# A change to a kernel

A Trainium2 kernel in raw Bass. Each change is traced through the code before it is run; then its result is given, and at the end why.

## The inputs

From the reference program:

~~~python
kernel_name = 'mk_sandwich_d1_jaxref_r4_b61a87'
_drawn_inputs = setup_inputs
def setup_inputs(seed: int=0):
    np.random.seed(seed)
    _w = jnp.asarray
    def _L0_attn_setup():
        import jax, jax.numpy as jnp
        import numpy as np
        N_IN = 256
        KSIZE = 31
        PAD_L = 30
        HEADS = 16
        key = jax.random.key(seed)
        k1, k2 = jax.random.split(key)
        B, T, C = (2, 512, N_IN)
        x = jax.random.normal(k1, (B, T, C), dtype=jnp.float32)
        w_lin = jax.random.normal(k2, (HEADS * KSIZE, C), dtype=jnp.float32) * (1.0 / np.sqrt(C))
        return {'x': x, 'w_lin': w_lin}
    _L0_attn_in = _L0_attn_setup()
    def _L0_ffn_setup():
        import jax, jax.numpy as jnp
        import numpy as np
        HIDDEN = 256
        MOE_FF = 128
        SHARED_FF = 704
        NUM_EXPERTS = 16
        TOP_K = 2
        NORM_TOPK = True
        key = jax.random.key(seed)
        ks = jax.random.split(key, 8)
        s = 0.02
        return {'layer_input': jax.random.normal(ks[0], (1, 512, HIDDEN), dtype=jnp.float32), 'gate_w': jax.random.normal(ks[1], (NUM_EXPERTS, HIDDEN), dtype=jnp.float32) * s, 'w_gate_up': jax.random.normal(ks[2], (NUM_EXPERTS, HIDDEN, 2 * MOE_FF), dtype=jnp.float32) * s, 'w_down': jax.random.normal(ks[3], (NUM_EXPERTS, MOE_FF, HIDDEN), dtype=jnp.float32) * s, 'shared_w_gate': jax.random.normal(ks[4], (SHARED_FF, HIDDEN), dtype=jnp.float32) * s, 'shared_w_up': jax.random.normal(ks[5], (SHARED_FF, HIDDEN), dtype=jnp.float32) * s, 'shared_w_down': jax.random.normal(ks[6], (HIDDEN, SHARED_FF), dtype=jnp.float32) * s, 'shared_gate_w': jax.random.normal(ks[7], (1, HIDDEN), dtype=jnp.float32) * s}
    _L0_ffn_in = _L0_ffn_setup()
    _d = {'L0_attn_x': _L0_attn_in['x'], 'L0_attn_w_lin': _L0_attn_in['w_lin'], 'L0_ffn_gate_w': _L0_ffn_in['gate_w'], 'L0_ffn_w_gate_up': _L0_ffn_in['w_gate_up'], 'L0_ffn_w_down': _L0_ffn_in['w_down'], 'L0_ffn_shared_w_gate': _L0_ffn_in['shared_w_gate'], 'L0_ffn_shared_w_up': _L0_ffn_in['shared_w_up'], 'L0_ffn_shared_w_down': _L0_ffn_in['shared_w_down'], 'L0_ffn_shared_gate_w': _L0_ffn_in['shared_gate_w']}
    _x0 = _d['L0_attn_x']
    _d['L0_attn_x'] = jax.random.normal(jax.random.fold_in(jax.random.key(seed), 1), (4, 2048, 256), dtype=_x0.dtype)
    del _x0
    return _d
def setup_inputs(seed=0):
    import zlib
    import numpy as np
    out = dict(_drawn_inputs(seed))
    spreads = {}
    factors = {}
    for name, (base, spread) in spreads.items():
        noise = np.random.default_rng([zlib.crc32(name.encode()), seed]).standard_normal(out[name].shape)
        drawn = base * np.exp(spread * noise) if base else spread * noise
        out[name] = jnp.asarray(drawn.astype(out[name].dtype))
    for name, factor in factors.items():
        out[name] = (out[name] * factor).astype(out[name].dtype)
    return out
~~~

## The kernel

This version passes the check below. Parts that the changes do not touch are left out, as marked.

~~~python
from contextlib import ExitStack
import concourse.bass as bass
from concourse import mybir
F32 = mybir.dt.float32
F32R = mybir.dt.float32r
BF16 = mybir.dt.bfloat16
U32 = mybir.dt.uint32
I32 = mybir.dt.int32
ALU = mybir.AluOpType
ACT = mybir.ActivationFunctionType
AX = mybir.AxisListType
P = 128
BATCH, SEQ, C = 4, 2048, 256
T = BATCH * SEQ
HEADS, KS, HC = 16, 31, 16
CC = C // P
J = 32
HALVES = 2
NB = T // J // HALVES
NBB = SEQ // J
HS, NG = 4, 4
SLOT_C = C // HS
MW = SLOT_C + HC
CB = 8
NCH = NB // CB
NT = T // P
FF, E, MF = 704, 16, 128
FT = 6
FL = FF - (FT - 1) * P
GW = 18
TOPK = 2
NBLK = T * TOPK // P + E - 1
SLOTS = (NBLK + 1) * P
NBK = NBLK + 1
# ... lines 35 to 38 left out
def build_program(nc, x, wd, gw, wsh, wdn, we, out):
    first_d = nc.dram_tensor("first_stores", [8, P, 4], F32).ap()
    xn_d = nc.dram_tensor("xn_scratch", [BATCH, NBB + 1, J, C], F32).ap()
    yn_d = nc.dram_tensor("yn_scratch", [NT, P, C], F32).ap()
    ynt_d = nc.dram_tensor("ynt_scratch", [NT, P, CC, P], F32).ap()
    x2_d = nc.dram_tensor("x2_scratch", [NT, P, C], F32).ap()
    sh_d = nc.dram_tensor("shared_scratch", [4 * FIRST, P, C], F32).ap()
    yg_d = nc.dram_tensor("expert_rows", [SLOTS, C], F32).ap()
    with ExitStack() as ctx:
        def sb(name, shape, dt=F32):
            return ctx.enter_context(nc.sbuf_tensor(name, shape, dt))
        ident = sb("ident", [P, P])
        ones = sb("ones", [P, P])
# ... lines 52 to 62 stand in the diff
        low = Area(ctx, nc, "low_parts", 4 * (CC * 2 * FF + FT * C))
        split = [sb("gh", [P, CC, 2 * FF], F32R), low.put("gl", [P, CC, 2 * FF], F32R, 0),
                 sb("dh", [P, FT, C], F32R), low.put("dl", [P, FT, C], F32R, 4 * CC * 2 * FF)]
        raw = low.put("graw", [P, CC, 2 * FF], F32, 0), low.put("draw", [P, FT, C], F32, 4 * CC * 2 * FF)
        sems = {n: ctx.enter_context(nc.semaphore("sh_" + n)) for n in Shared.SEMS}
        rows = Area(ctx, nc, "rows", 3 * 8192)
# ... lines 69 to 75 stand in the diff
        so = sb("so", [P, 4, C])
        s_kept = ctx.enter_context(nc.semaphore("kept"))
        x_full = ctx.enter_context(nc.semaphore("e_x_full"))
        yo_out = [ctx.enter_context(nc.semaphore(f"e_yo_out{k}")) for k in range(8)]
        xg_in = [ctx.enter_context(nc.semaphore(f"e_xg_in{k}")) for k in range(8)]
        with ExitStack() as inner:
            parts = Area(inner, nc, "expert_parts", 2 * E * 3 * C * 4)
            eh = parts.put("eh", [P, E, 3 * C], F32R, 0)
            el = parts.put("el", [P, E, 3 * C], F32R, E * 3 * C * 4)
            xg = inner.enter_context(nc.sbuf_tensor("xg", [P, 4, C], F32))
            block = ctx.enter_context(nc.Block())
            leave_last = route_and_share(nc, block, sh, sems, we, split, parts, eh, el, xg, xg_in, turned, ynt_d, yn_d, logits, slots, share, shgate, ids,
                            block_expert, ident, ones, top, so, s_kept, sh_d, x_full, pb)
            experts(nc, block, sh, leave_last, sems, eh, el, xg, xg_in, x_full, yo, yo_out, s_kept, ids, first_d, yn_d, yg_d, ident, ones, block_expert, pb)
        shared_and_combine(nc, block, sh, yo_out, sems, split, turned, ynt_d, x2_d, yg_d, s_kept, sh_d, neg_half, eps, slots, share, shgate, out, pb)
class Area:
    def __init__(self, ctx, nc, name, size):
        self.nc, self.start = nc, -(-nc.sbuf_base // 32) * 32
        ctx.enter_context(nc.sbuf_tensor(name, [P, size // 4 + 8], F32))
    def put(self, name, shape, dt, at):
        return self.nc.alloc_sbuf_tensor_at(name, shape, dt, offset=self.start + at)
# ... lines 97 to 99 left out
        self.nc, self.logits, self.s_step, self.steps = nc, logits, s_step, 0
        self.iota = sb("iota_i", [P, E], I32)
        self.rev = sb("rev", [P, E])
        self.best = sb("best", [P, TOPK, NT])
        self.which = sb("which", [P, TOPK, NT])
    def done(self, ve, ins):
        self.steps += 1
        ins.then_inc(self.s_step, 1)
        ve.wait_ge(self.s_step, self.steps)
# ... lines 109 to 125 left out
def skewed(eng, count, *work):
# ... lines 127 to 133 left out
    for i in range(-lead, lag):
        step(i, i % 2)
    with eng.Fori(0, turns) as k:
        for u in range(U):
# ... lines 138 to 144 stand in the diff
    with ExitStack() as ctx:
        def sb(name, shape, dt=F32):
            return ctx.enter_context(nc.sbuf_tensor(name, shape, dt))
        def sem(name):
            return ctx.enter_context(nc.semaphore(name))
        taps_low = Area(ctx, nc, "taps_low", 4 * CC * 2 * J * HEADS)
        wraw = taps_low.put("wraw", [P, CC, 2 * J, HEADS], F32, 0)
        wl = taps_low.put("wl", [P, CC, 2 * J, HEADS], F32R, 0)
# ... lines 153 to 165 left out
        probs = sb("probs", [P, NB, NG, J])
        xbd = sb("xbd", [P, 2, CB + 1, HS + 1, NG, HC])
        am = sb("am", [P, 2, CB * NG, 2, J])
        mask = sb("mask", [P, 2, J])
        xr = sb("xr", [P, 2, 2, C])
        rs = sb("rs", [P, 2, HEADS])
        av = sb("av", [P, 2, 2, C])
        st2 = sb("st2", [P, 2, 4, 6])
        total2 = sb("total2", [P, 2, 4, 2])
        apart2 = sb("apart2", [P, 2, 4])
# ... lines 176 to 182 stand in the diff
        spare = ew[:].rearrange("p a b g k r -> p (a b g k r)")
        pick = spare[:, 0:top.EARLY * E].rearrange("p (t e) -> p t e", e=E)
        rest = spare[:, top.EARLY * E:2 * top.EARLY * E].rearrange("p (t e) -> p t e", e=E)
        gh, gl, dh, dl = split
        graw, draw = raw
        names = """ve_passed sp_passed w_in0 w_in1 w_hi w_lo zeros consts ident_ok places_ok gw_in padded
            x_in0 x_in1 st_ok sum_ok var_ok dev_ok norm_ok xn_ok xn_out0 xn_out1
# ... lines 190 to 196 stand in the diff
        psx_pair, psl_pair, pse_pair = pb[0], (banks[:, 1:3], banks[:, 3:5]), banks[:, 5:7]
        pso_pair = banks[:, 0:2], banks[:, 2:4]
        pso, psy = (pb[0:2], pb[2:4]), (pb[7][:, 0:C], pb[7][:, C:2 * C])
        xn_rows = xn_d.rearrange("a b j c -> (a b) j c")
# ... lines 201 to 219 left out
        def at(h, i, f):
            if 0 <= i < 16:
                f(h * 16 + i)
        @block.sync
        def _(sp):
# ... lines 225 to 232 left out
            def load_xs(n):
# ... lines 234 to 237 left out
                if n % NCH == 0:
                    for k in range(2):
                        wait_apart(sp, s["sp_passed"], s[f"xn_out{k}"], (n // NCH + 1) * (NPR * 16))
                sp.wait_ge(s["pso_full"], n + 1)
                start = n // NCH * (2 * (NBB + 1)) + n % NCH * CB + n % NCH // (NCH // 2)
                for k in range(HS):
                    sp.dma_start(xbd[32 * k:32 * k + 32, q, :, k].rearrange("p b g r -> p b (g r)"),
                                 xn_rows[bass.ds(start, CB + 1), :, k * SLOT_C:(k + 1) * SLOT_C].rearrange("b j c -> j b c")
                                 ).then_inc(s[f"xs_in{q}"], 16)
            def load_xr(n):
                sp.wait_ge(s["x2_ok"], n * 2 + 2)
# ... lines 249 to 262 stand in the diff
                if h == 0 and i == 0:
                    sp.dma_start(gws[:], gw).then_inc(s["gw_in"], 16)
                    sp.wait_ge(s["zeros"], 1)
                    for a in range(BATCH):
                        sp.dma_start(xn_d[a, 0], av[0:J, 0, 0]).then_inc(s["padded"], 16)
            def product_step(h, i):
# ... lines 269 to 276 stand in the diff
                        sp.wait_ge(s[f"ynt_first{n}"], 32)
                    for n in range(2):
# ... lines 279 to 286 stand in the diff
            nc.gpsimd.memset(neg_half[:], -0.5).then_inc(s["consts"], 1)
            nc.gpsimd.memset(ident[:], 0.0).then_inc(s["consts"], 1)
            po.wait_ge(s["zeros"], 1)
            po.wait_ge(s["consts"], 2)
            nc.gpsimd.affine_select(out=ident[:], in_=ident[:], compare_op=ALU.not_equal, fill=1.0, base=0,
                                    pattern=[[-1, P]], channel_multiplier=1).then_inc(s["ident_ok"], 1)
            def places(i):
# ... lines 294 to 297 left out
                if i == 2:
                    nc.gpsimd.memset(ones[:], 1.0).then_inc(s["consts"], 1)
                    nc.gpsimd.memset(mask[:], 1.0).then_inc(s["consts"], 1)
                    nc.gpsimd.iota(top.iota[:], pattern=[[-1, E]], base=E, channel_multiplier=0).then_inc(s["consts"], 1)
                    nc.gpsimd.memset(eps[:], EPS).then_inc(s["consts"], 1)
                    po.wait_ge(s["consts"], 6)
                    po.wait_ge(s["places_ok"], 2)
                if 3 <= i < 3 + HS:
# ... lines 306 to 309 left out
                    nc.gpsimd.affine_select(out=mask[part, 0], in_=mask[part, 0], compare_op=ALU.is_ge, fill=0.0, base=-2,
                                            pattern=[[-1, J]], channel_multiplier=1).then_inc(s["places_ok"], 1)
                    nc.gpsimd.affine_select(out=mask[part, 1], in_=mask[part, 1], compare_op=ALU.is_ge, fill=0.0, base=0,
                                            pattern=[[1, J]], channel_multiplier=-1).then_inc(s["places_ok"], 1)
                    po.wait_ge(s["places_ok"], 5 + 4 * k)
                    nc.gpsimd.affine_select(out=mask[part, 1], in_=mask[part, 1], compare_op=ALU.is_ge, fill=0.0, base=J - 2,
                                            pattern=[[-1, J]], channel_multiplier=1).then_inc(s["places_ok"], 1)
                    po.wait_ge(s["places_ok"], 6 + 4 * k)
            def scales(n, q, total_, apart_, by, rstd_, shift_, k, lo, hi):
                part = slice(lo, hi)
                nc.gpsimd.tensor_tensor(apart_[:, q, part], apart_[:, q, part], apart_[:, q, part], ALU.mult).then_inc(s[f"var{k}_ok"], 1)
                nc.gpsimd.tensor_scalar(by[:, q, part], total_[:, q, part, 1], -1.0 / 64, 4 * EPS, ALU.mult, ALU.add).then_inc(s[f"var{k}_ok"], 1)
                po.wait_ge(s[f"var{k}_ok"], n * 3 + 2)
                nc.gpsimd.tensor_tensor(by[:, q, part], by[:, q, part], apart_[:, q, part], ALU.add).then_inc(s[f"var{k}_ok"], 1)
                po.wait_ge(s[f"var{k}_ok"], n * 3 + 3)
                nc.gpsimd.tensor_tensor(by[:, q, part], by[:, q, part], neg_half[:, 0:hi - lo], ALU.pow).then_inc(s[f"dev{k}_ok"], 1)
                po.wait_ge(s[f"dev{k}_ok"], n + 1)
                nc.gpsimd.tensor_tensor(rstd_[:, q, part], by[:, q, part], by[:, q, part], ALU.add).then_inc(s[f"norm{k}_ok"], 1)
                nc.gpsimd.tensor_tensor(shift_[:, q, part], total_[:, q, part, 0], by[:, q, part], ALU.mult).then_inc(s[f"norm{k}_ok"], 1)
            def scales1(n):
                po.wait_ge(s["sum_ok"], n * 2 + 2)
                scales(n, n % 2, total, apart, spread_by, rstd, shift, "", 0, 2)
            def scales23(h, i):
                j = h * (NCH + 2) + i
                po.wait_ge(s["sum2_ok"], j * 2 + 2)
                scales(j, i % 2, total2, apart2, spread_by2, rstd2, shift2, 2, 0 if i < NCH else 2, 4 if i >= 2 else 2)
# ... lines 336 to 347 stand in the diff
                    places(i)
                if h == 0 and 9 <= i < 13:
                    part = slice((i - 9) % 2 * FF, (i - 9) % 2 * FF + FF)
                    po.wait_ge(s["g_hi"], i - 8)
                    nc.gpsimd.tensor_tensor(gl[:, (i - 9) // 2, part], graw[:, (i - 9) // 2, part],
                                            gh[:, (i - 9) // 2, part].bitcast(F32), ALU.subtract)
                if h == 0 and 13 <= i < 16:
                    po.wait_ge(s["g_hi"], i - 8)
# ... lines 356 to 361 left out
            po.sem_inc(s["x2_ok"], 4)
            flow(taps_step, product_step)
        @block.vector
        def _(ve):
# ... lines 366 to 391 left out
            def joined(st_, total_, apart_, q, part, ok):
                nc.vector.scalar_tensor_tensor(total_[:, q, part], st_[:, q, part, 1:3], -1.0, st_[:, q, part, 4:6],
                                               ALU.mult, ALU.subtract).then_inc(s[ok], 1)
                nc.vector.tensor_tensor(apart_[:, q, part], st_[:, q, part, 1], st_[:, q, part, 4], ALU.subtract).then_inc(s[ok], 1)
            def joined23(h, i):
                if i < NCH:
                    ve.wait_ge(s["st2_ok"], (h * NCH + i) * 2 + 2)
                if i >= 2:
                    ve.wait_ge(s["st3_ok"], (h * NCH + i - 2) * 2 + 2)
                joined(st2, total2, apart2, i % 2, slice(0 if i < NCH else 2, 4 if i >= 2 else 2), "sum2_ok")
            def masked(n):
                h, i, q = n // NCH, n % NCH, n % 2
                if i == 0:
                    ve.wait_ge(s["probs_ok"], (h + 1) * J)
# ... lines 406 to 416 stand in the diff
                den = pso_pair[q][:, :, 0:NG * MW].rearrange("p t (g w) -> p t g w", g=NG)[:, :, :, SLOT_C:SLOT_C + HS]
                ve.wait_ge(s["pso_full"], n + 3)
                nc.vector.reciprocal(rs[:].rearrange("p t (k g) -> p t g k", g=NG), den).then_inc(s["rs_ok"], 1)
                ve.wait_ge(s["rs_ok"], n + 1)
                for t in range(2):
                    pv = pso[q][t][:, 0:NG * MW].rearrange("p (g w) -> p g w", g=NG)
                    nc.vector.tensor_tensor(
                        av[:, q, t].rearrange("p (k g r) -> p g k r", k=HS, g=NG),
                        pv[:, :, 0:SLOT_C].rearrange("p g (k r) -> p g k r", k=HS),
                        rs[:, t].rearrange("p (k g) -> p g k", g=NG)[:, :, :, None].to_broadcast([P, NG, HS, HC]),
                        ALU.mult).then_inc(s["av_ok"], 1)
                for t in range(2):
                    ve.wait_ge(s["av_ok"], n * 2 + t + 5)
                    nc.vector.bn_stats(st2[:, q, t], av[:, q, t]).then_inc(s["st2_ok"], 1)
            def moments3(n):
# ... lines 432 to 438 stand in the diff
                at(h, i + 3, moments)
                if h == 0 and i == -2:
                    for c in range(CC):
                        ve.wait_ge(s["w_hi"], c + 1)
                        nc.vector.tensor_tensor(wl[:, c], wraw[:, c], wh[:, c].bitcast(F32), ALU.subtract).then_inc(s["w_lo"], 1)
            def product_step(h, i):
# ... lines 445 to 449 left out
                if h == 1 and i == NCH + 1:
                    split_low(nc, ve, sems, *turned, 0)
            flow(taps_step, product_step)
            top.done(ve, nc.vector.tensor_copy(top.rev[:], top.iota[:]))
            ve.wait_ge(s["lg_ok"], top.EARLY + 2)
            top.find(ve, 0, top.EARLY, pick, rest)
        @block.scalar
        def _(act):
# ... lines 458 to 465 left out
            def normal(n):
# ... lines 467 to 470 left out
                for u in range(2):
                    nc.scalar.activation(xn[:, q, u], xt[:, q, u], ACT.Identity,
                                         scale=rstd[:, q, u:u + 1], bias=shift[:, q, u:u + 1]).then_inc(s["xn_ok"], 1)
            def high(n):
                act.wait_ge(s["psx_full"], n * 2 + 2)
                nc.scalar.activation(xth[:, n % 2].rearrange("p u c -> p (u c)"), psx_pair, ACT.Copy).then_inc(s["xth_ok"], 1)
            def exps(n):
                act.wait_ge(s["sub_ok"], n * 2 + 6)
                both = ew[:, n % 2].rearrange("p u g k r -> p (u g k r)")
# ... lines 480 to 489 stand in the diff
                    act.wait_ge(s["psg_full"], n * 2 + 2)
                    nc.scalar.activation(logits[:, m:m + 1, :], psy[t][:, None, 0:GW], ACT.Copy).then_inc(s["lg_ok"], 1)
            def centred(n):
                q = n % 2
                act.wait_ge(s["norm2_ok"], (n // NCH * (NCH + 2) + n % NCH + 1) * 2)
                for t in range(2):
                    nc.scalar.activation(av[:, q, t], av[:, q, t], ACT.Identity, scale=rstd2[:, q, t:t + 1],
                                         bias=shift2[:, q, t:t + 1]).then_inc(s["z_ok"], 1)
            def normal2(n):
                q = n % 2
                act.wait_ge(s["norm2_ok"], (n // NCH * (NCH + 2) + n % NCH + 3) * 2)
# ... lines 501 to 507 stand in the diff
                if n > 1:
                    act.wait_ge(s[f"ynt_first{q}"], min(n // 2, 2) * 16)
                if n > 5:
                    act.wait_ge(s[f"ynt_out{q}"], n // 2 * 16 - 32)
                for t in range(2):
                    act.wait_ge(s["psy_full"], n * 2 + 2)
# ... lines 514 to 527 stand in the diff
                if h == 0 and 4 <= i < 7:
                    act.dma_start(draw[:, 2 * i - 8:2 * i - 6], wdn[:, 2 * i - 8:2 * i - 6]).then_inc(s["g_in"], 16)
                if h == 0 and i == 8:
                    act.wait_ge(s["g_in"], 7 * 16)
                if h == 0 and 8 <= i < 12:
                    part = slice(i % 2 * FF, i % 2 * FF + FF)
                    nc.scalar.activation(gh[:, i // 2 - 4, part], graw[:, i // 2 - 4, part], ACT.Copy).then_inc(s["g_hi"], 1)
                if h == 0 and 12 <= i < 15:
                    nc.scalar.activation(dh[:, 2 * i - 24:2 * i - 22], draw[:, 2 * i - 24:2 * i - 22], ACT.Copy
                                         ).then_inc(s["g_hi"], 1)
            def product_step(h, i):
                at(h, i - 6, put_logits)
# ... lines 540 to 545 stand in the diff
        @block.tensor
        def _(pe):
            for name, credit in (("psl_full", 4), ("pse_full", 4), ("pso_full", 2)):
                pe.sem_inc(s[name], credit)
            pe.wait_ge(s["ident_ok"], 1)
            def turn_x(n):
                if n == NPR:
                    pe.wait_ge(s["av_ok"], (NCH - 1) * 2 + 4)
                for u in range(2):
# ... lines 555 to 557 left out
                    for c in range(CC):
                        ins = nc.tensor.transpose(psx[u][:, c * P:(c + 1) * P], xn[:, n % 2, u, c * P:(c + 1) * P], ident[:])
                    ins.then_inc(s["psx_full"], 1)
            def taps(n):
# ... lines 562 to 564 left out
                for u in range(2):
# ... lines 566 to 569 left out
                    for c in range(CC):
                        if n == 0:
                            pe.wait_ge(s["w_lo"], c + 1)
                        for a, w in ((xth, wh), (xth, wl), (xtl, wh)):
                            ins = nc.tensor.matmul(psl[q][u][:], a[:, q, u, c * P:(c + 1) * P],
# ... lines 575 to 577 left out
                    ins.then_inc(s["psl_full"], 1)
            def turn_e(n):
                for u in range(2):
                    pe.wait_ge(s["exp_ok"], n * 2 + u + 1)
                    for g in range(NG):
                        ins = nc.tensor.transpose(pse[u][:, g * P:(g + 1) * P],
                                                  ew[:, n % 2, u, g].rearrange("p k r -> p (k r)"), ident[:])
                    ins.then_inc(s["pse_full"], 1)
            def products(n, t):
# ... lines 587 to 593 stand in the diff
                            e = t * (CB // 2) + b
                            ins = nc.tensor.matmul(pso[q][t][J * b:J * b + J, g * MW:(g + 1) * MW],
                                                   am[:, q, e * NG + g, side], xbd[:, q, e + side, :, g, :],
                                                   start=(g == 0 and side == 0), stop=(g == NG - 1 and side == 1),
                                                   skip_group_check=True)
                if t == 1:
                    ins.then_inc(s["pso_full"], 1)
            def turn_yn(n):
                for t in range(2):
                    m = n * 2 + t
                    pe.wait_ge(s["yn_ok"], m + 5)
                    pe.wait_ge(s["lg_ok"], n * 2 + 2)
                    for c in range(CC):
                        ins = nc.tensor.transpose(psy[t][:, c * P:(c + 1) * P], yn[:, n % 2, t, c * P:(c + 1) * P], ident[:])
                    ins.then_inc(s["psy_full"], 1)
            def router(n):
                if n == 0:
                    pe.wait_ge(s["gw_in"], 16)
                pe.wait_ge(s["ynt_ok"], n * 2 + 2)
                for t in range(2):
                    for c in range(CC):
                        ins = nc.tensor.matmul(psy[t][:, 0:GW], ynt[:, n % 2, t, c], gws[:, c, :],
# ... lines 616 to 623 stand in the diff
                at(h, i, lambda n: products(n, 0))
                at(h, i - 5, turn_yn)
                at(h, i, lambda n: products(n, 1))
                if h == 1 and NCH + 2 <= i < NCH + 6:
                    part = i - NCH - 2
                    if part % 2 == 0:
                        pe.wait_ge(s["av_ok"], HALVES * NCH * 2 + part)
# ... lines 631 to 633 left out
FIRST = 7
LATER = CHUNKS - FIRST
class Shared:
    SEMS = "yt_in0 yt_in1 yh_ok yl_ok gu_full sg_ok hf_ok hh_ok hl_ok dn_full so_ok e_lo".split()
    def __init__(self, nc, sems, split, turned, ynt_d, shgate, pb):
        self.nc, self.ynt_d, self.shgate, self.pb = nc, ynt_d, shgate, pb
# ... lines 640 to 664 left out
    def leave(self, act, n, to):
        act.wait_ge(self.s["dn_full"], n + 1)
        for t in range(4):
            o, done = to(t)
            bank, part = self.result(n, t)
            self.nc.scalar.activation(o, self.pb[bank][:, None, part], ACT.Copy,
                                      scale=self.shgate[:, n * 4 + t:n * 4 + t + 1]).then_inc(done, 1)
# ... lines 672 to 684 left out
    def gate_up(self, pe, n, m, halves=(0, 1)):
# ... lines 686 to 690 left out
        for half in halves if m < FT - 1 else (0,):
            col = (2 * m + half) * P
            j = 0
            for c in range(CC):
                for w, y in ((self.gh, self.yh), (self.gh, self.yl), (self.gl, self.yh)):
                    ins = self.nc.tensor.matmul(self.pb[2 * k + half][:], w[:, c, col:col + P], y[:, n % 2, c, :],
# ... lines 697 to 700 left out
    def down(self, pe, n, m):
# ... lines 702 to 706 left out
        for t in range(4):
            bank, part = self.result(n, t)
            o = self.pb[bank][:, part]
            for j, (a, w) in enumerate(terms):
                ins = self.nc.tensor.matmul(o, a[:, g, t * P:(t + 1) * P], w[:, m, :],
# ... lines 712 to 742 left out
GROUP = 5
LISTS = NT * TOPK
GROUPS = -(-LISTS // GROUP)
# ... lines 746 to 749 left out
def route_and_share(nc, block, sh, sems, we, split, parts, eh, el, xg, xg_in, turned, ynt_d, yn_d, logits, slots, share, shgate, ids,
                    block_expert, ident, ones, top, so, s_kept, sh_d, x_full, pb):
    NBT = -(-NBK // P)
    LATE = NT - top.EARLY
    rev, best = top.rev, top.best
    with ExitStack() as ctx:
        def sb(name, shape, dt=F32):
            return ctx.enter_context(nc.sbuf_tensor(name, shape, dt))
        eraw = sb("eraw", [P, 2, 3 * C])
        blk_i = sb("blk_i", [P, NBT], I32)
# ... lines 760 to 768 stand in the diff
        edge = sb("edge", [P, E + 1])
        cnt = sb("cnt", [P, E])
        nblk = sb("nblk", [P, E])
        cblk = sb("cblk", [P, E])
        base = sb("base", [P, E])
        slot_f = sb("slot_f", [P, TOPK, NT])
        row_f = sb("row_f", [P, TOPK, NT])
        blk_f = sb("blk_f", [P, TOPK, NT])
# ... lines 777 to 779 left out
        def by_tile(name, at, dt=F32):
# ... lines 781 to 783 left out
        hot = [by_tile(f"hot{k}", half_l + 4096 * k) for k in range(TOPK)]
        cs, ones_l, upto = by_expert("cs", half_l + 8192), by_expert("ones_l", half_l + 12288), by_expert("upto", half_l + 16384)
        pos = by_tile("pos", half_l + 20480)
        both = by_tile("both", half_h, F32R)
        at = by_tile("at", half_h + 4096)
        below = parts.put("below", [P, P], F32, half_h + 8192)
        below_r = parts.put("below_r", [P, P], F32R, half_h + 8704)
# ... lines 791 to 798 stand in the diff
        @block.sync
        def _(sp):
            def load_expert(e):
                if e > 1:
                    sp.wait_ge(s["e_lo"], e - 1)
                sp.dma_start(eraw[:, e % 2:e % 2 + 1], we[e:e + 1].rearrange("e p w -> p e w")).then_inc(s[f"e_in{e % 2}"], 16)
            for n in range(FIRST):
                for m in range(FT):
                    k = n * FT + m
                    if m == 1:
                        load_turned(sp, sems, turned[0], ynt_d, n + 2)
# ... lines 810 to 817 left out
        def _(po):
            nc.gpsimd.iota(blk_i[:], pattern=[[P, NBT]], base=0, channel_multiplier=1).then_inc(s["iota_ok"], 1)
            nc.gpsimd.memset(below[:], 1.0).then_inc(s["below_ok"], 1)
            nc.gpsimd.memset(ones_l[:], 1.0).then_inc(s["iota_ok"], 1)
            po.wait_ge(s["below_ok"], 1)
# ... lines 823 to 829 stand in the diff
                if g > 1:
                    po.wait_ge(s["taken_ok"], g - 1)
                for j in range(g * GROUP, min(g * GROUP + GROUP, LISTS)):
                    t, k, w = j // TOPK, j % TOPK, j % (2 * GROUP)
                    ins = nc.gpsimd.tensor_scalar(in_row[:, w], col[:, 0:P], row_f[:, k, t:t + 1], None, ALU.is_equal)
                ins.then_inc(s["rowed_ok"], 1)
            po.wait_ge(s["ids_ok"], 1)
            for b in range(4):
                gather_rows(nc, xg[:, b], yn_d, ids, b).then_inc(xg_in[b], 16)
        @block.scalar
        def _(act):
# ... lines 841 to 854 left out
            for n in range(FIRST):
                for m in range(FT):
                    k = n * FT + m
                    sh.silu(act, n, m)
                    if m == 1 and n > 0:
                        leave(n - 1)
                    sh.inner_high(act, n, m)
                    if k == 3:
                        exponents()
                    if m == 2:
# ... lines 865 to 870 stand in the diff
            act.wait_ge(s_kept, (FIRST - 1) * 16)
            sh.leave(act, FIRST - 1, lambda t: (so[:, t:t + 1], s["so_ok"]))
        @block.vector
        def _(ve):
            v = nc.vector
            def done(ins):
                top.done(ve, ins)
# ... lines 878 to 880 left out
            def chosen():
# ... lines 882 to 884 left out
                v.tensor_tensor(both[:], hot[0][:], hot[1][:], ALU.add).then_inc(s["both_ok"], 1)
# ... lines 886 to 913 left out
            def places():
                half = NT // 2
                ve.wait_ge(s["sums_ok"], 4)
                for k in range(2):
                    done(v.tensor_tensor(pos[:, half * k:half * k + half], pb[6 + k][:].rearrange("p (t e) -> p t e", e=E),
                                         upto[:, :, half * k:half * k + half].rearrange("p e t -> p t e"), ALU.add))
            def slots_of(k):
                done(v.tensor_tensor(at[:], hot[k][:], pos[:], ALU.mult))
                done(v.tensor_reduce(slot_f[:, k], at[:], AX.X, ALU.add))
                done(v.tensor_copy(slots[:, :, k], slot_f[:, k]))
            def rows_and_blocks():
                done(v.tensor_scalar(blk_f[:], slot_f[:], 1.0 / P, -(P - 1.0) / (2 * P), ALU.mult, ALU.add))
# ... lines 926 to 931 stand in the diff
                done(v.memset(block_expert[:, NBK:], 0))
                done(v.tensor_tensor(passed[:], cblk[:, None, :].to_broadcast([P, NBT, E]),
                                     blk[:, :, None].to_broadcast([P, NBT, E]), ALU.is_le))
                done(v.tensor_reduce(bcol[:], passed[:], AX.X, ALU.add))
                v.tensor_scalar(bcol[:], bcol[:], float(E - 1), None, ALU.min).then_inc(s["bcol_ok"], 1)
            def listed(g):
                if g > 1:
# ... lines 939 to 946 stand in the diff
                if e == 13:
                    ve.wait_ge(s["taken_ok"], GROUPS)
                v.tensor_tensor(el[:, e:e + 1], eraw[:, e % 2:e % 2 + 1], eh[:, e:e + 1].bitcast(F32),
                                ALU.subtract).then_inc(s["e_lo"], 1)
            for n in range(FIRST):
                for m in range(FT):
                    k = n * FT + m
                    sh.gated(ve, n, m)
                    if m == 3:
                        sh.split_low(ve, n + 1)
                    if k in LOW_AT and k > 34:
# ... lines 958 to 966 stand in the diff
                    if k == 1:
                        chosen()
                    if k == 3:
                        counts()
# ... lines 971 to 992 left out
        def _(pe):
            hb = both[:].rearrange("p t e -> p (t e)")
            def sums(of):
                for k in range(2):
                    nc.tensor.matmul(pb[6 + k][:], of[:], hb[:, 512 * k:512 * k + 512], start=True, stop=True).then_inc(s["sums_ok"], 1)
            def take(g):
                pe.wait_ge(s["listed_ok"], g + 1)
# ... lines 1000 to 1006 stand in the diff
                k = n * FT + m
                if k == 2:
                    pe.wait_ge(s["below_ok"], 3)
# ... lines 1010 to 1014 left out
                if k == 11:
                    pe.wait_ge(s["bcol_ok"], 1)
                    for c in range(NBT):
                        ins = nc.tensor.matmul(pb[7][0:1, c * P:(c + 1) * P], bcol[:, c:c + 1], ident[:], start=True, stop=True)
                    ins.then_inc(s["turn_ok"], 1)
# ... lines 1020 to 1023 left out
                if k == FIRST * FT - 1:
                    pe.sem_inc(x_full, 8)
                    pe.wait_ge(sems["hf_ok"], FIRST * FT - 1)
                    for b in range(2):
                        pe.wait_ge(xg_in[b], 16)
                        for c in range(CC):
                            ins = nc.tensor.transpose(pb[b][:, c * P:(c + 1) * P], xg[:, b, c * P:(c + 1) * P], ident[:])
# ... lines 1031 to 1033 left out
def experts(nc, block, sh, leave_last, sems, eh, el, xg, xg_in, x_full, yo, yo_out, s_kept, ids, first_d, yn_d, yg_d, ident, ones, block_expert, pb):
    with ExitStack() as ctx:
        def sb(name, shape, dt=F32):
            return ctx.enter_context(nc.sbuf_tensor(name, shape, dt))
        def sem(name):
            return ctx.enter_context(nc.semaphore(name))
        R = 8
# ... lines 1041 to 1050 left out
        px, pg, ph, py = pb[0:2], pb[2:4], pb[4:6], pb[6:8]
# ... lines 1052 to 1054 left out
        def steps(eng, step, first=0):
# ... lines 1056 to 1062 left out
        def rows(r):
            return xg[:, r] if r < R // 2 else xg2[:, r - R // 2]
        def parts(n, r, *work):
# ... lines 1066 to 1087 left out
        def _(pe):
            def turn_x(b, r):
                pe.wait_ge(xg_in[r], (b - r) * (16 // R) + 16)
                for c in range(CC):
                    ins = nc.tensor.transpose(px[r % 2][:, c * P:(c + 1) * P], rows(r)[:, c * P:(c + 1) * P], ident[:])
# ... lines 1093 to 1098 left out
            def gate_up(b, r):
# ... lines 1100 to 1102 left out
                for c in range(CC):
                    for a, w in ((xh, eh), (xh, el), (xl, eh)):
                        ins = nc.tensor.matmul(pg[r % 2][:, 0:2 * MF], a[:, r % 2, c * P:(c + 1) * P],
# ... lines 1106 to 1113 left out
            def down(b, r):
# ... lines 1115 to 1117 left out
                for j, (a, w) in enumerate(((hh, eh), (hh, el), (hl, eh))):
                    ins = nc.tensor.matmul(py[r % 2][:, 0:C], a[:, r % 2], w[:, bass.ds(e, 1), 2 * C:3 * C],
# ... lines 1120 to 1161 left out
def shared_and_combine(nc, block, sh, yo_out, sems, split, turned, ynt_d, x2_d, yg_d, s_kept, sh_d, neg_half, eps, slots, share, shgate, out, pb):
    out_t = out.rearrange("a (n p) c -> (a n) p c", p=P)
    R, AHEAD = 8, 4
# ... lines 1165 to 1175 left out
    UNITS = len(order)
# ... lines 1177 to 1182 left out
    with ExitStack() as ctx:
        def sb(name, shape, dt=F32):
            return ctx.enter_context(nc.sbuf_tensor(name, shape, dt))
        y = sb("cy", [P, R, 2, TOPK, C])
        x2 = sb("cx2", [P, R, 2, C])
# ... lines 1188 to 1358 left out
    wd = ring.transpose(2, 1, 0).reshape(CC, P, 2 * J, HEADS).transpose(1, 0, 2, 3)
    g = np.concatenate([i["L0_ffn_gate_w"], i["L0_ffn_shared_gate_w"], np.zeros((GW - E - 1, C), "f")], 0)
    gw = g.T.reshape(CC, P, GW).transpose(1, 0, 2)
    gate, up = i["L0_ffn_shared_w_gate"], i["L0_ffn_shared_w_up"]
    rows = [a[m * P:(m + 1) * P] for m in range(FT) for a in (gate, up)]
    wsh = np.concatenate(rows, 0).T.reshape(CC, P, 2 * FF).transpose(1, 0, 2)
    dn = np.concatenate([i["L0_ffn_shared_w_down"].T, i["L0_ffn_shared_w_down"].T[FF - FL:]], 0)
    wdn = dn.reshape(FT, P, C).transpose(1, 0, 2)
# ... lines 1367 to 1381 left out
~~~

## The check

Each version is built for the chip and then run in the instruction-level simulator with its race detector on. The run must end, and the outputs must be finite and agree with the reference within bounds. A version can fail by a data race, a semaphore race, a deadlock, NaN or inf, wrong values, a read of memory that it has not written, or a refusal by the build. The simulator fills memory that was never written with NaN and refuses most reads of bytes that still belong to an earlier tile.

## Change 1, to the kernel above

~~~diff
--- before.py
+++ after.py
@@ -52,11 +52,12 @@
         neg_half = sb("neg_half", [P, 4])
         eps = sb("eps", [P, 4])
         logits = sb("logits", [P, NT, GW])
-        slots = sb("slots", [P, NT, TOPK], U32)
-        share = sb("share", [P, NT, TOPK])
-        shgate = sb("shgate", [P, NT])
-        ids = sb("ids", [P, NBK], U32)
-        block_expert = sb("block_expert", [1, NBK + 12], I32)
+        later = Area(ctx, nc, "later", 2496)
+        slots = later.put("slots", [P, NT, TOPK], U32, 0)
+        share = later.put("share", [P, NT, TOPK], F32, 512)
+        shgate = later.put("shgate", [P, NT], F32, 1024)
+        ids = later.put("ids", [P, NBK], U32, 1280)
+        block_expert = later.put("block_expert", [1, NBK + 12], I32, 1856)
         banks = ctx.enter_context(nc.psum_tensor("bank", [P, 8, 512], F32))
         pb = [banks[:, i] for i in range(8)]
         top = TopTwo(nc, logits, sb, ctx.enter_context(nc.semaphore("top_step")))
@@ -69,7 +70,7 @@
         turned = (rows.put("yt", [P, 2, 4, CC, P], F32, 0), rows.put("yh", [P, 2, CC, 512], F32R, 8192),
                   rows.put("yl", [P, 2, CC, 512], F32R, 16384))
         sh = Shared(nc, sems, split, turned, ynt_d, shgate, pb)
-        attention(nc, x, wd, gw, wsh, wdn, split, raw, rows, sems, turned, sh, xn_d, yn_d, ynt_d, x2_d, ident, ones, neg_half, eps, logits, top, banks, pb)
+        attention(nc, x, wd, gw, wsh, wdn, split, raw, rows, sems, turned, sh, xn_d, yn_d, ynt_d, x2_d, ident, ones, neg_half, eps, logits, top, later, banks, pb)
         work = Area(ctx, nc, "work", 3 * 8192)
         sh.work_in(work)
         yo = work.put("yo", [P, 8, C], F32, 16384)
@@ -138,7 +139,7 @@
             step(k * U + (lag + u), (lag + u) % 2)
     for i in range(lag + U * turns, count + lag):
         step(i, i % 2)
-def attention(nc, x, wd, gw, wsh, wdn, split, raw, rows, sems, turned, sh, xn_d, yn_d, ynt_d, x2_d, ident, ones, neg_half, eps, logits, top, banks, pb):
+def attention(nc, x, wd, gw, wsh, wdn, split, raw, rows, sems, turned, sh, xn_d, yn_d, ynt_d, x2_d, ident, ones, neg_half, eps, logits, top, later, banks, pb):
     x_blk = x.rearrange("(h u) (b j) c -> h (u b) j c", h=HALVES, j=J)
     x_nat = x.rearrange("a (n p) c -> (a n) p c", p=P)
     NPR = J // 2
@@ -176,7 +177,8 @@
         spread_by2 = sb("spread_by2", [P, 2, 4])
         rstd2 = sb("rstd2", [P, 2, 4])
         shift2 = sb("shift2", [P, 2, 4])
-        x2 = sb("x2", [P, 2, 2, C])
+        x2_two = sb("x2", [P, 2, 2, C])
+        x2 = (x2_two[:, 0], x2_two[:, 1], later.put("x2_third", [P, 2, C], F32, 0)[:])
         yn = sb("yn", [P, 2, 2, C])
         ynt = sb("ynt", [P, 2, 2, CC, P])
         gws = sb("gws", [P, CC, GW])
@@ -190,7 +192,7 @@
             psx_full xth_ok xtl_ok psl_full mx_ok sub_ok exp_ok pse_full probs_ok
             xs_in0 xs_in1 am_ok pso_full rs_ok av_ok st2_ok sum2_ok  var2_ok dev2_ok norm2_ok
             z_ok xr_in0 xr_in1 x2_ok st3_ok yn_ok psy_full ynt_ok psg_full lg_ok
-            x2_out0 x2_out1 yn_out0 yn_out1 ynt_out0 ynt_out1 ynt_first0 ynt_first1 g_in g_hi""".split()
+            x2_out0 x2_out1 x2_out2 yn_out0 yn_out1 ynt_out0 ynt_out1 ynt_first0 ynt_first1 g_in g_hi""".split()
         s = {n: sem(n) for n in names}
         block = ctx.enter_context(nc.Block())
         psx, psl, pse = (pb[0][:, 0:C], pb[0][:, C:2 * C]), (pb[1:3], pb[3:5]), pb[5:7]
@@ -249,14 +251,7 @@
                 sp.dma_start(xr[:, n % 2], x_nat[bass.ds(n * 2, 2)].rearrange("t p c -> p t c")).then_inc(s[f"xr_in{n % 2}"], 16)
             def store_x2(n):
                 sp.wait_ge(s["x2_ok"], n * 2 + 6)
-                sp.dma_start(x2_d[bass.ds(n * 2, 2)].rearrange("t p c -> p t c"), x2[:, n % 2]).then_inc(s[f"x2_out{n % 2}"], 16)
-            def store_yn(n):
-                sp.wait_ge(s["yn_ok"], n * 2 + 6)
-                sp.dma_start(yn_d[bass.ds(n * 2, 2)].rearrange("t p c -> p t c"), yn[:, n % 2]).then_inc(s[f"yn_out{n % 2}"], 16)
-            def store_ynt(n):
-                sp.wait_ge(s["ynt_ok"], n * 2 + 2)
-                sp.dma_start(ynt_d[bass.ds(n * 2, 2)].rearrange("n p c t -> p n c t"), ynt[:, n % 2]
-                             ).then_inc(s[f"ynt_{'first' if n < 4 else 'out'}{n % 2}"], 16)
+                sp.dma_start(x2_d[bass.ds(n * 2, 2)].rearrange("t p c -> p t c"), x2[n % 3]).then_inc(s[f"x2_out{n % 3}"], 16)
             def taps_step(h, i):
                 at(h, i + 4, load_x)
                 at(h, i + 2, store_xn)
@@ -269,8 +264,6 @@
                 at(h, i + 2, load_xs)
                 at(h, i, load_xr)
                 at(h, i - 2, store_x2)
-                at(h, i - 4, store_yn)
-                at(h, i - 5, store_ynt)
                 if h == 1 and i == 8:
                     sp.wait_ge(s["psl_full"], HALVES * NPR * 2 + 4)
                     for n in range(2):
@@ -279,8 +272,10 @@
                         load_turned(sp, sems, turned[0], ynt_d, n)
             flow(taps_step, product_step)
             for q in range(2):
-                for name in ("x2_out", "yn_out", "ynt_out"):
+                for name in ("yn_out", "ynt_out"):
                     sp.wait_ge(s[f"{name}{q}"], HALVES * NCH * 8 - (32 if name == "ynt_out" else 0))
+            for q in range(3):
+                sp.wait_ge(s[f"x2_out{q}"], len(range(q, HALVES * NCH, 3)) * 16)
         @block.gpsimd
         def _(po):
             nc.gpsimd.memset(av[0:J, 0, 0], 0.0).then_inc(s["zeros"], 1)
@@ -336,12 +331,12 @@
             def residual(n):
                 q = n % 2
                 po.wait_ge(s[f"xr_in{q}"], n // 2 * 16 + 16)
-                if n > 1:
-                    po.wait_ge(s[f"x2_out{q}"], n // 2 * 16)
-                    po.wait_ge(s["yn_ok"], n * 2 + 2)
+                if n > 2:
+                    po.wait_ge(s[f"x2_out{n % 3}"], n // 3 * 16)
+                    po.wait_ge(s["yn_ok"], n * 2)
                 for t in range(2):
                     po.wait_ge(s["z_ok"], n * 2 + t + 1)
-                    nc.gpsimd.tensor_tensor(x2[:, q, t], av[:, q, t], xr[:, q, t], ALU.add).then_inc(s["x2_ok"], 1)
+                    nc.gpsimd.tensor_tensor(x2[n % 3][:, t], av[:, q, t], xr[:, q, t], ALU.add).then_inc(s["x2_ok"], 1)
             def taps_step(h, i):
                 at(h, i + 3, scales1)
                 if h == 0:
@@ -406,11 +401,12 @@
                 if n == 0:
                     wait_apart(ve, s["ve_passed"], s["places_ok"], PLACES)
                 ve.wait_ge(s["pso_full"], n + 1)
-                H = CB // 2 * NG
-                for t in range(2):
+                B = CB // 4
+                H = B * NG
+                for t in range(4):
                     nc.vector.tensor_tensor(
                         am[:, q, t * H:(t + 1) * H],
-                        probs[:, bass.ds(i * CB + t * (CB // 2), CB // 2)].rearrange("p b g j -> p (b g) j")[:, :, None, :].to_broadcast([P, H, 2, J]),
+                        probs[:, bass.ds(i * CB + t * B, B)].rearrange("p b g j -> p (b g) j")[:, :, None, :].to_broadcast([P, H, 2, J]),
                         mask[:, None].to_broadcast([P, H, 2, J]), ALU.mult).then_inc(s["am_ok"], 1)
             def divided(n):
                 q = n % 2
@@ -432,7 +428,7 @@
                 ve.wait_ge(s["norm2_ok"], (n // NCH * (NCH + 2) + n % NCH + 1) * 2)
                 for t in range(2):
                     ve.wait_ge(s["x2_ok"], n * 2 + t + 5)
-                    nc.vector.bn_stats(st2[:, n % 2, 2 + t], x2[:, n % 2, t]).then_inc(s["st3_ok"], 1)
+                    nc.vector.bn_stats(st2[:, n % 2, 2 + t], x2[n % 3][:, t]).then_inc(s["st3_ok"], 1)
             def taps_step(h, i):
                 at(h, i - 1, spread)
                 at(h, i + 1, low)
@@ -480,10 +476,17 @@
                 nc.scalar.activation(both, both, ACT.Exp).then_inc(s["exp_ok"], 2)
             def keep(n):
                 if n == NPR:
-                    act.wait_ge(s["am_ok"], NCH * 2)
+                    act.wait_ge(s["am_ok"], NCH * 4)
                 act.wait_ge(s["pse_full"], n * 2 + 6)
                 nc.scalar.activation(probs[:, :, :, bass.ds(n % NPR * 2, 2)].rearrange("p b g j -> p g b j"),
                                      pse_pair.rearrange("p u (g b) -> p g b u", g=NG), ACT.Copy).then_inc(s["probs_ok"], 2)
+            def store_yn(n):
+                act.wait_ge(s["yn_ok"], n * 2 + 6)
+                act.dma_start(yn_d[bass.ds(n * 2, 2)].rearrange("t p c -> p t c"), yn[:, n % 2]).then_inc(s[f"yn_out{n % 2}"], 16)
+            def store_ynt(n):
+                act.wait_ge(s["ynt_ok"], n * 2 + 2)
+                act.dma_start(ynt_d[bass.ds(n * 2, 2)].rearrange("n p c t -> p n c t"), ynt[:, n % 2]
+                             ).then_inc(s[f"ynt_{'first' if n < 4 else 'out'}{n % 2}"], 16)
             def put_logits(n):
                 for t in range(2):
                     m = n * 2 + t
@@ -501,7 +504,7 @@
                 if n > 1:
                     act.wait_ge(s[f"yn_out{q}"], n // 2 * 16)
                 for t in range(2):
-                    nc.scalar.activation(yn[:, q, t], x2[:, q, t], ACT.Identity, scale=rstd2[:, q, 2 + t:3 + t],
+                    nc.scalar.activation(yn[:, q, t], x2[n % 3][:, t], ACT.Identity, scale=rstd2[:, q, 2 + t:3 + t],
                                          bias=shift2[:, q, 2 + t:3 + t]).then_inc(s["yn_ok"], 1)
             def turned_out(n):
                 q = n % 2
@@ -514,14 +517,14 @@
                     nc.scalar.activation(ynt[:, q, t], psy[t].rearrange("p (c t) -> p c t", c=CC), ACT.Copy
                                          ).then_inc(s["ynt_ok"], 1)
             def taps_step(h, i):
-                at(h, i - 2, keep)
                 at(h, i + 1, high)
-                at(h, i - 1, exps)
                 if h == 0 and i == -2:
                     weights_high(0)
                 at(h, i + 2, normal)
                 if h == 0 and i == -2:
                     weights_high(1)
+                at(h, i - 2, keep)
+                at(h, i - 1, exps)
                 if h == 0 and 0 <= i < 4:
                     part = slice(i % 2 * FF, i % 2 * FF + FF)
                     act.dma_start(graw[:, i // 2, part], wsh[:, i // 2, part]).then_inc(s["g_in"], 16)
@@ -540,6 +543,8 @@
                 at(h, i - 2, centred)
                 at(h, i - 4, normal2)
                 at(h, i - 5, turned_out)
+                at(h, i - 4, store_yn)
+                at(h, i - 5, store_ynt)
                 if h == 1 and i == NCH - 2:
                     split_high(nc, act, sems, turned[0], turned[1], 0)
             flow(taps_step, product_step)
@@ -587,7 +592,7 @@
                 q = n % 2
                 pe.wait_ge(s[f"xs_in{q}"], (n // 2 + 1) * 16 * HS)
                 pe.wait_ge(s["av_ok"], n * 2 + t + 1)
-                pe.wait_ge(s["am_ok"], n * 2 + t + 1)
+                pe.wait_ge(s["am_ok"], n * 4 + t * 2 + 2)
                 for g in range(NG):
                     for side in range(2):
                         for b in range(CB // 2):
@@ -616,8 +621,8 @@
                                                start=(c == 0), stop=(c == CC - 1))
                     ins.then_inc(s["psg_full"], 1)
             def taps_step(h, i):
+                at(h, i + 1, turn_x)
                 at(h, i - 2, turn_e)
-                at(h, i + 1, turn_x)
                 at(h, i, taps)
             def product_step(h, i):
                 at(h, i - 6, router)
@@ -760,9 +765,9 @@
         blk = sb("blk", [P, NBT])
         col_i = sb("col_i", [P, NBK], I32)
         col = sb("col", [P, NBK], BF16)
-        ids_f = sb("ids_f", [P, NBK])
-        own_i = sb("own_i", [P, 2], I32)
-        own = sb("own", [P, 2])
+        col_f = sb("col_f", [P, NBK])
+        own_i = sb("own_i", [P, NT], I32)
+        own = sb("own", [P, NT])
         gap = sb("gap", [P, NT])
         den = sb("den", [P, NT])
         zs = sb("zs", [P, NT])
@@ -791,8 +796,8 @@
         ones_r = parts.put("ones_r", [P, P], F32R, half_h + 9216)
         pick = parts.put("pick", [P, LATE, E], F32, half_h + 9728)
         rest = parts.put("rest", [P, LATE, E], F32, half_h + 10240)
-        in_row = parts.put("in_row", [P, 2 * GROUP, P], BF16, 15 * 3 * C * 4)
-        in_blk = parts.put("in_blk", [P, 2 * GROUP, 2, NBK], BF16, (E + 13) * 3 * C * 4)
+        in_row = parts.put("in_row", [P, 2 * GROUP, P], F32R, 14 * 3 * C * 4)
+        in_blk = parts.put("in_blk", [P, 2 * GROUP, NBK], F32R, (E + 13) * 3 * C * 4)
         names = """e_in0 e_in1 e_hi iota_ok below_ok gap_ok exp_ok both_ok sums_ok cs_ok bcol_ok turn_ok
             rows_ok listed_ok rowed_ok taken_ok ids_ok""".split()
         s = {n: ctx.enter_context(nc.semaphore("r_" + n)) for n in names} | {n: sems[n] for n in ("so_ok", "e_lo")}
@@ -823,7 +828,7 @@
             nc.gpsimd.affine_select(out=below[:], in_=below[:], compare_op=ALU.is_gt, fill=0.0, base=0,
                                     pattern=[[1, P]], channel_multiplier=-1).then_inc(s["below_ok"], 1)
             nc.gpsimd.iota(col_i[:], pattern=[[1, NBK]], base=0, channel_multiplier=0).then_inc(s["iota_ok"], 1)
-            nc.gpsimd.iota(own_i[:], pattern=[[0, 2]], base=0, channel_multiplier=1).then_inc(s["iota_ok"], 1)
+            nc.gpsimd.iota(own_i[:], pattern=[[P, NT]], base=-T // 2, channel_multiplier=1).then_inc(s["iota_ok"], 1)
             for g in range(GROUPS):
                 if g == 0:
                     po.wait_ge(s["rows_ok"], 1)
@@ -865,6 +870,8 @@
                         sh.split_high(act, n + 1)
                     if k in COPY_AT:
                         e = COPY_AT[k]
+                        if e == 14:
+                            act.wait_ge(s["taken_ok"], GROUPS)
                         act.wait_ge(s[f"e_in{e % 2}"], e // 2 * 16 + 16)
                         nc.scalar.activation(eh[:, e:e + 1], eraw[:, e % 2:e % 2 + 1], ACT.Copy).then_inc(s["e_hi"], 1)
         def leave_last(act):
@@ -926,6 +933,7 @@
                 done(v.tensor_scalar(blk_f[:], blk_f[:], 12582912.0, 12582912.0, ALU.add, ALU.subtract))
                 done(v.tensor_copy(own[:], own_i[:]))
                 done(v.tensor_copy(col[:], col_i[:]))
+                done(v.tensor_copy(col_f[:], col_i[:]))
                 v.scalar_tensor_tensor(row_f[:], blk_f[:], -float(P), slot_f[:], ALU.mult, ALU.add).then_inc(s["rows_ok"], 1)
             def block_columns():
                 done(v.tensor_copy(blk[:], blk_i[:]))
@@ -939,8 +947,7 @@
                     ve.wait_ge(s["taken_ok"], g - 1)
                 for j in range(g * GROUP, min(g * GROUP + GROUP, LISTS)):
                     t, k, w = j // TOPK, j % TOPK, j % (2 * GROUP)
-                    v.tensor_scalar(in_blk[:, w, 0], col[:], blk_f[:, k, t:t + 1], float(t), ALU.is_equal, ALU.mult)
-                    ins = v.tensor_scalar(in_blk[:, w, 1], col[:], blk_f[:, k, t:t + 1], own[:, 0:1], ALU.is_equal, ALU.mult)
+                    ins = v.tensor_scalar(in_blk[:, w], col_f[:], blk_f[:, k, t:t + 1], own[:, t:t + 1], ALU.is_equal, ALU.mult)
                 ins.then_inc(s["listed_ok"], 1)
             def expert_low(e):
                 ve.wait_ge(s["e_hi"], e + 1)
@@ -958,9 +965,7 @@
                         expert_low(LOW_AT[k])
                     if k == LIST_FROM + GROUPS + 1:
                         ve.wait_ge(s["taken_ok"], GROUPS)
-                        done(v.tensor_copy(ids_f[:], pb[6][:, NBK:2 * NBK]))
-                        v.scalar_tensor_tensor(ids[:], pb[6][:, 0:NBK], float(P), ids_f[:], ALU.mult, ALU.add
-                                               ).then_inc(s["ids_ok"], 1)
+                        v.tensor_scalar(ids[:], pb[6][:, 0:NBK], T / 2, None, ALU.add).then_inc(s["ids_ok"], 1)
                     sh.inner_low(ve, n, m)
                     if k == 0:
                         choose()
@@ -1000,7 +1005,7 @@
                 pe.wait_ge(s["rowed_ok"], g + 1)
                 for j in range(g * GROUP, min(g * GROUP + GROUP, LISTS)):
                     w = j % (2 * GROUP)
-                    ins = nc.tensor.matmul(pb[6][:, 0:2 * NBK], in_row[:, w], in_blk[:, w].rearrange("p v w -> p (v w)"),
+                    ins = nc.tensor.matmul(pb[6][:, 0:NBK], in_row[:, w], in_blk[:, w],
                                            start=(j == 0), stop=(j == LISTS - 1), skip_group_check=True)
                 ins.then_inc(s["taken_ok"], 1)
             def between(n, m):
~~~

### Trace

1. The hunks, in order.
- `slots`, `share`, `shgate`, `ids` and `block_expert` move into an `Area` named `later` of 2496 bytes, which `attention` also receives.
- `x2` becomes three buffers, the third being `x2_third` at byte 0 of `later`. A semaphore `x2_out2` is added.
- `store_yn` and `store_ynt` move from the sync queue to the scalar queue. SP's final waits become three for x2.
- `residual` waits for slot `n % 3` and for `yn_ok` at `n*2`.
- `masked` issues four instructions. The waits in `keep` and `products` follow.
- `moments3` and `normal2` read `x2[n % 3]`.
- Scalar `taps_step` runs `keep` and `exps` after `high` and `normal`. PE runs `turn_x` before `turn_e`.
- Routing: `col_f`, 64-wide `own`, F32R `in_row` at expert 14's bytes, F32R `in_blk`, an added wait at `e == 14`, one-step `ids`, and a 144-column matmul.

2. Layout of `later`. NBK = 128 + 15 + 1 = 144. The offsets are slots 0–512, share 512–1024, shgate 1024–1280, ids 1280–1856, and block_expert 1856–1856+624 = 2480. No two of these overlap. `x2_third` covers 0–2048 and so aliases four of them and part of block_expert. Their printed writers are in `route_and_share`, a later Block; in attention `top.find` uses `best` and `which`, which are separate. Could an x2 store still be reading then? SP ends with `x2_out{q}` at `len(range(q, 32, 3)) * 16`, which is 11, 11 and 10 stores. All are awaited.

3. Can a Python tuple be indexed with `n % 3`? `at` tests `0 <= i < 16` and passes `h * 16 + i`. The existing `'first' if n < 4` also needs a plain integer, so n is static. `x2[n % 3]` has shape [P,2,C] in all three cases.

4. Reuse of x2. At n=3, slot 0 needs one store: `n // 3 * 16` = 16. At n=17, slot 2 was stored for 2, 5, 8, 11 and 14, which is five, and 17//3 = 5. At n=31, slot 1 had ten, and 31//3 = 10. `yn_ok` carries a credit of 4, since `store_yn` expects `n*2+6`. `normal2(n-3)` is complete at 4 + 2(n-2) = 2n, exactly the wait. The `bn_stats` read of x2[n-3] feeds the `norm2_ok` that `normal2` awaited, so it is earlier too.

5. Did the older, stronger `yn_ok` wait protect anything else? `normal2(j-2)` reads `rstd2[:, q, 2:4]` and `shift2`, and `scales23(j+2)` rewrites them on Pool. Formerly `residual(j)` waited for `normal2(j-2)`. Now `residual(j+1)` does, at 2(j+1) = 4 + 2(j-1). Safety therefore needs `residual(j+1)` ahead of `scales23(j+2)` on Pool. Other chains: `centred(j)` precedes `normal2(j-2)` in the scalar stream, so `z_ok` does not help, and PE's `turn_yn` in the step of `products(j+2)` awaits only `normal2(j-3)`. Pool's product_step is in left-out lines. Inputs to `residual(i-2)` are ready before those of `scales23` for `i-1`, and an offset of `i-2` for `scales23` would also put `residual(j+1)` first. Only the sequence `scales23(j+2)`, then `residual(j+1)`, leaves this open. It is a possible race, not an established one.

6. The moved stores. The scalar stream runs `normal2(i-4)`, `turned_out(i-5)`, `store_yn(i-4)`, `store_ynt(i-5)`. Each store waits on the completion count of its own producer, 2n+6 and 2n+2, already issued on that queue. `normal2(n)` rewrites yn after `yn_out` reaches `n//2*16`, and after `turned_out(n-2)` one step earlier saw `psy_full`, which covers PE's read. `ynt` at n=6 waits for `ynt_out0` = 16, the store of n=4. SP's final counts are 256 and 224, unchanged. The waits removed from SP are not needed by `load_xs` (own `pso_full`) or `load_xr` (own `x2_ok`).

7. `masked`. B = 2 and H = 8; four pieces cover 0–32 = `CB*NG`. At n=0, PE t=0 uses e = 0..3, entries 0–15, which are pieces 0 and 1, and waits for 2. For t=1 it waits for 4. At n=31 the waits are 126 and 128, the latter the total. `keep(16)` waits for 64 = 16*4. The rewrite of `am` is still behind `pso_full` at n+1, which with the credit of 2 means `products(n-2)` is finished.

8. The tap reorder. Is there a cycle? Scalar step i: `high(i+1)` needs PE `turn_x(i+1)`, first in PE step i, which needs `normal(i+1)` and `high(i)` from scalar step i-1. PE step i-1 holds `turn_e(i-3)`, needing `exps(i-3)` from scalar step i-2, and `taps(i-1)`. None looks forward. Does `turn_e(n)` still follow the `keep(n-1)` read of `pse`? It awaits only `exp_ok`. Scalar step n+1 issues `keep(n-1)` before `exps(n)`, as before, and the queue is strict FIFO. Does `high(i+1)` still follow `taps(i-1)`'s read of `xth`? `turn_x(i+1)` comes after that tap step, and the Trainium skill's TensorE page says matmuls complete in program order. Vector `spread(n)` rewrites `ew` behind `psl_full(n)`, whose taps follow `turn_e(n-2)` on PE. That closes too.

9. Routing memory. `in_row` is 10*128*4 = 5120 bytes at 14*3072 = 43008, ending at 48128, below `eh`'s 49152. It overlaps experts 14 and 15. The scalar copy of 14 now waits for `taken_ok` = GROUPS = 26, and 15 follows. `in_blk` is 10*144*4 = 5760 bytes, the old size, across `el` 13 and 14; `expert_low(13)` waits for all groups. Could the new scalar wait deadlock? PE takes the last group only after about LIST_FROM+25 units, each needing scalar work, so expert 14's copy must not be scheduled earlier. COPY_AT is left out. Loading 14 already needs `e_lo` at 13, that is `expert_low(12)`, so its copy comes late, close to `expert_low(13)`, which has the same wait.

10. Values. `own` is 128t + p - 4096, from -4096 to 4095, at most 12 significant bits. That centring keeps the values narrow for F32R. `in_row` is 0 or 1. Each occupied slot receives one nonzero product, and adding `T / 2` restores the token. Token 4096 contributes 0 and becomes 4096, which is right. Empty slots become 4096, a valid row. The exact F32R width is not in the Trainium skill.

11. Operand legality. Pool writes `in_row` from SBUF `col`. Both scalar pointers of `in_blk` are fp32. Vector alone reads PSUM for `ids`. The matmul is 128 by 144 inside bank 6, both operands F32R. `own_i` is written by the same iota and increment, `own` and `col_f` pass through `done`, and `row_f` through `rows_ok`. Extra SBUF is about 0.5 KiB.

12. Weighing. No certain fault emerges. Open are Pool's order for `rstd2`, the placement of expert 14's copy, and F32R width. The riskiest new access is `residual`'s write to `x2[n % 3]`, closed by `po.wait_ge(s["yn_ok"], n * 2)` with the matching `x2_out` wait. The forecast is a pass, with a data race as the likeliest alternative.

Verdict before the run: it passes the check (chance of passing: 75 in 100).

### Result

The version failed with a data race.

~~~text
RaceCondition: Single-core race (core 0)
WRITE(rstd2) without proper synchronization with prior op READ(rstd2) which is Activation instruction #471, but this WRITE is only synchronized with Activation instructions through #470.
Prior Instruction I-3653 : ACT Activation wait:S[yn_out1]>=224 out=[dt.float32@yn_set+512:[[1024, 128], [1, 256]]] in=[dt.float32@x2_third_68_set:[[512, 128], [1, 256]], dt.float32@shift2_set+6:[[8, 128], [1, 1]], dt.float32@rstd2_set+6:[[8, 128], [1, 1]], 0] func=ActivationFunctionType.Identity  update:S[yn_ok]++1
Current Instruction I-1507 :  PL TensorTensor wait:S[dev2_ok]>=36 out=[dt.float32@rstd2_set+6:[[8, 128], [1, 2]]] in=[dt.float32@spread_by2_set+6:[[8, 128], [1, 2]], dt.float32@spread_by2_set+6:[[8, 128], [1, 2]]] op=AluOpType.add  update:S[norm2_ok]++1
~~~

## Trying a fix

Step 5 found it: Pool's `dev2_ok>=36` is `scales23(1, 17)`; `yn_out1>=224` with `x2_third` is `normal2(29)`. With j = 29, step 5's protecting `residual(30)` reaches only `normal2(27)`; even `residual(31)` stops at 28. A `yn_ok` wait inside `scales23` guards every rewrite, both halves' ends included.

~~~diff
--- before.py
+++ after.py
@@ -328,4 +328,6 @@
                 j = h * (NCH + 2) + i
                 po.wait_ge(s["sum2_ok"], j * 2 + 2)
+                if i >= 2:
+                    po.wait_ge(s["yn_ok"], (h * NCH + i) * 2 - 2)
                 scales(j, i % 2, total2, apart2, spread_by2, rstd2, shift2, 2, 0 if i < NCH else 2, 4 if i >= 2 else 2)
             def residual(n):
~~~

At (1, 17) the wait is 64, the credit of 4 plus 30 finished pairs, so `normal2(29)` is complete before `rstd2` and `shift2` change. No cycle should arise: `sum2_ok` already rests on `centred(i-2)`, and `normal2(i-4)` follows it on the scalar queue needing only earlier scales. The three x2 buffers stay. The remaining risk is a fault in the routing hunks, such as the unprinted `COPY_AT` order, that this race hid. Chance of passing: 80 in 100.

The patched version passed the check.

The passing run confirms that the added `yn_ok` wait closes the race; the patched version was not run on a chip. It cures the fault and keeps the third buffer, giving up only Pool's freedom to run ahead. "With j = 29" misreads step 5: `normal2(j-2)` gives j = 31, hence `residual(32)`. "needing only earlier scales" omits `yn_out`. Restoring `n * 2 + 2` in `residual` would also close this race, by the order that the first version had, but it was not run and would take back the slack that the third buffer gives. No routing hunk was tested alone.

## Why change 1 failed

Engines run in parallel and synchronize only through semaphores, as the Trainium skill says, so Pool may rewrite a scale only when some chain of waits puts the rewrite behind the last read of the old value. Before the change `residual` waited for `n * 2 + 2`, and `scales23` inherited that through `st3_ok` and `x2_ok`.

On a chip `normal2(29)` can stall on the `yn` store while Pool rewrites its scale, giving a wrong `yn`. The harm is possible on timing; not run.

The trace in hindsight. Step 5 went wrong. It found the right pair but wrote that "Only the sequence `scales23(j+2)`, then `residual(j+1)`, leaves this open." It never tried the last trip. With j=31, `scales23` at h*NCH+i=33 would need `residual(32)`, and `at` stops at i=15, so no Pool order helps. `scales23` with `i >= 2` and the tail read in `joined23` show that the trips 16 and 17 exist.

Step 12 then listed this as open rather than certain. Its other two open points, the copy of expert 14 and the F32R width, are untouched by the repair. The patched version has them and passed the simulator; neither was tried on a chip.

To carry over. When a wait is weakened, for example because a skewed pipeline gains a buffer, list every other buffer that the wait protected, directly or through a chain of other waits. Evaluate the replacement at the drain trips, where the later stage call may no longer exist.
